# A change to a kernel

A Trainium2 kernel in Tile for eight cores. Each change is traced through the code before it is run; then its result is given, and at the end why.

## The inputs

From the reference program:

~~~python
kernel_name = 'mk_seq_preln_d1_jaxref_r4_29c9e0'
_drawn_inputs = setup_float32
def setup_float32(seed: int=0):
    np.random.seed(seed)
    _w = jnp.asarray
    def _L0_attn_setup():
        import jax, jax.numpy as jnp
        import numpy as np
        NUM_HEADS = 16
        def _l2_normalize_complex(z):
            n = jnp.sqrt(jnp.sum(jnp.abs(z) ** 2, axis=-1, keepdims=True))
            return z / n
        key = jax.random.key(0)
        k1, k2, k3, k4 = jax.random.split(key, 4)
        B, S, D = (4, 1024, 512)
        scale = 1.0 / np.sqrt(D)
        return {'x': jax.random.normal(k1, (B, S, D), dtype=jnp.float32), 'W_q': jax.random.normal(k2, (D, D), dtype=jnp.float32) * scale, 'W_kv': jax.random.normal(k3, (D, D), dtype=jnp.float32) * scale, 'W_o': jax.random.normal(k4, (D, D), dtype=jnp.float32) * scale}
    _L0_attn_in = _L0_attn_setup()
    def _L0_ffn_setup():
        import jax, jax.numpy as jnp
        import numpy as np
        B, S, H, I = (1, 64, 512, 1536)
        def _quantized_matmul(x, w, scale):
            wq = w.astype(jnp.float8_e4m3fn).astype(x.dtype)
            y = jnp.einsum('bsi,io->bso', x, wq)
            return y * scale
        key = jax.random.key(0)
        ks = jax.random.split(key, 7)
        return {'x': jax.random.normal(ks[0], (B, S, H), dtype=jnp.float32), 'gate_w': jax.random.normal(ks[1], (H, I), dtype=jnp.float32) * 0.02, 'up_w': jax.random.normal(ks[2], (H, I), dtype=jnp.float32) * 0.02, 'down_w': jax.random.normal(ks[3], (I, H), dtype=jnp.float32) * 0.02, 'gate_scale': jax.random.uniform(ks[4], (I,), dtype=jnp.float32, minval=0.5, maxval=1.5), 'up_scale': jax.random.uniform(ks[5], (I,), dtype=jnp.float32, minval=0.5, maxval=1.5), 'down_scale': jax.random.uniform(ks[6], (H,), dtype=jnp.float32, minval=0.5, maxval=1.5)}
    _L0_ffn_in = _L0_ffn_setup()
    _d = {'L0_attn_x': _L0_attn_in['x'], 'L0_attn_W_q': _L0_attn_in['W_q'], 'L0_attn_W_kv': _L0_attn_in['W_kv'], 'L0_attn_W_o': _L0_attn_in['W_o'], 'L0_ffn_gate_w': _L0_ffn_in['gate_w'], 'L0_ffn_up_w': _L0_ffn_in['up_w'], 'L0_ffn_down_w': _L0_ffn_in['down_w'], 'L0_ffn_gate_scale': _L0_ffn_in['gate_scale'], 'L0_ffn_up_scale': _L0_ffn_in['up_scale'], 'L0_ffn_down_scale': _L0_ffn_in['down_scale']}
    _x0 = _d['L0_attn_x']
    _d['L0_attn_x'] = jax.random.normal(jax.random.fold_in(jax.random.key(0), 1), (4, 512, 512), dtype=_x0.dtype)
    del _x0
    return _d
def setup_float32(seed=0):
    import zlib
    import numpy as np
    out = dict(_drawn_inputs(seed))
    spreads = {}
    factors = {}
    for name, (base, spread) in spreads.items():
        noise = np.random.default_rng([zlib.crc32(name.encode()), seed]).standard_normal(out[name].shape)
        drawn = base * np.exp(spread * noise) if base else spread * noise
        out[name] = jnp.asarray(drawn.astype(out[name].dtype))
    for name, factor in factors.items():
        out[name] = (out[name] * factor).astype(out[name].dtype)
    return out
def setup_inputs():
    return {k: jnp.asarray(v).astype(jnp.bfloat16) for k, v in setup_float32(0).items()}
~~~

## The kernel

This version passes the check below.

~~~python
import numpy as np
from concourse import mybir
from concourse.libnrt import (
    PhysicalAddress,
    get_dma_mask_from_physical,
    logical_to_physical_core_id,
)
BF = mybir.dt.bfloat16
F32 = mybir.dt.float32
U16 = mybir.dt.uint16
I32 = mybir.dt.int32
ACTF = mybir.ActivationFunctionType
ALU = mybir.AluOpType
AB = ("core_a", "core_b")
ALL = ("core_a", "core_b", "hbm")
E20 = float(np.exp(20.0))
def input_shard_spec():
    return {
        "L0_attn_x": (AB, "hbm", None),
        "L0_attn_W_q": ("hbm", AB),
        "L0_attn_W_o": (ALL, None),
        "L0_ffn_gate_w": ("hbm", AB),
        "L0_ffn_up_w": ("hbm", AB),
        "L0_ffn_down_w": (AB, "hbm"),
        "L0_ffn_down_scale": ("hbm",),
        "L0_ffn_up_scale": (AB,),
    }
def _bf16(a):
    import ml_dtypes
    return np.ascontiguousarray(a.astype(ml_dtypes.bfloat16))
def _constants():
    n = np.arange(32)
    re = np.zeros((32, 16))
    im = np.zeros((32, 16))
    g_rr = np.zeros((16, 32))
    g_ii = np.zeros((16, 32))
    g_x = np.zeros((16, 32))
    alt = (-1.0) ** n
    re[:, 0] = 1 / np.sqrt(32)
    im[:, 0] = alt / np.sqrt(32)
    g_rr[0] = 1 / 32
    g_ii[0] = alt / 32
    for j in range(1, 16):
        c = np.cos(2 * np.pi * j * n / 32)
        s = np.sin(2 * np.pi * j * n / 32)
        re[:, j] = np.sqrt(2 / 32) * c
        im[:, j] = -np.sqrt(2 / 32) * s
        g_rr[j] = c / 32
        g_ii[j] = -c / 32
        g_x[j] = -s / 32
    fwd = np.zeros((128, 128))
    for h in range(4):
        for r, m in enumerate((re, im)):
            fwd[h * 32 : h * 32 + 32, r * 64 + h * 16 : r * 64 + h * 16 + 16] = m
    inv = np.zeros((128, 3, 128))
    for h in range(4):
        for half in range(2):
            r = slice(half * 64 + h * 16, half * 64 + h * 16 + 16)
            for t, g in enumerate((g_rr, g_ii, g_x)):
                inv[r, t, h * 32 : h * 32 + 32] = g
    ones = np.kron(np.eye(8), np.ones((16, 16)))
    return _bf16(np.concatenate([np.eye(128), fwd, ones, inv.reshape(128, 384), np.triu(np.ones((128, 128))), np.ones((128, 128))], axis=1))
def _phys(arm, rank):
    lg = arm.logical - arm.logical % 8 + rank
    return logical_to_physical_core_id(lg, arm.node_id_4 & 1, trn_type="TRN2")
def _mask(arm, src, dst):
    return get_dma_mask_from_physical(_phys(arm, src), _phys(arm, dst))
def _send(cc, arm, dst, out_ap, in_ap, sem):
    pa = PhysicalAddress.from_phys(_phys(arm, dst), node_id=arm.node_id_4)
    cc.remote_dma(
        out_ap,
        in_ap,
        remote_sem=sem,
        pid=pa.pnc,
        routing_id=pa.rid,
        dma_engine_mask=_mask(arm, arm.logical % 8, dst),
    )
def kernel(tc, ins, outs):
    nc = tc.nc
    x_d, wq_d, wkv_d, wo_d = (ins["L0_attn_" + k] for k in ("x", "W_q", "W_kv", "W_o"))
    gw_d, uw_d, dw_d = (ins["L0_ffn_" + k] for k in ("gate_w", "up_w", "down_w"))
    gs_d, us_d, ds_d = (ins["L0_ffn_" + k] for k in ("gate_scale", "up_scale", "down_scale"))
    out = outs[0]
    const_d = nc.inline_tensor(_constants(), name="const_tab")
    ET = mybir.EngineType
    with (
        tc.sbuf_pool(name="w", bufs=1) as wp,
        tc.sbuf_pool(name="work", bufs=2) as sp,
        tc.psum_pool(name="pt", bufs=2) as pt,
        tc.psum_pool(name="pa", bufs=4) as pa,
        tc.psum_pool(name="po", bufs=1) as po,
        tc.manual_schedule(engines={ET.PE, ET.Activation, ET.DVE, ET.SP, ET.Pool}),
    ):
        qall, oall = (wp.tile([128, 8, 256], BF, name=n) for n in ("qall", "oall"))
        gall = [wp.tile([128, 8, 256], BF, name=f"gall{j}") for j in range(3)]
        uall = [wp.tile([128, 8, 256], BF, name=f"uall{j}") for j in range(3)]
        dall = wp.tile([128, 8, 768], BF, name="dall")
        carry = wp.tile([128, 4], F32, name="carry")
        yall = [wp.tile([128, 8, w], BF, name=f"yall{i}") for i, w in enumerate((512, 256, 256))]
        x_sb = wp.tile([128, 2, 512], BF, name="x_sb")
        const = wp.tile([128, 1024], BF, name="const")
        raw = {k: wp.tile([128, 768], BF, name="raw_" + k) for k in "gud"}
        wraw = {"q": wp.tile([128, 2, 128], BF, name="w_q"), "o": wp.tile([64, 512], BF, name="w_o")}
        wkv_sb = wp.tile([128, 4, 512], BF, name="wkv_sb")
        dsc = wp.tile([128, 256], BF, name="dsc")
        scl = wp.tile([12, 128], BF, name="scl")
        ush = wp.tile([128, 3], F32, name="ush")
        ush_raw = wp.tile([128, 3], BF, name="ush_raw")
        ident, fwd, ones = const[:, 0:128], const[:, 128:256], const[:, 256:384]
        upper, rest = const[:, 768:896], const[:, 768:1024]
        inv = const[:, 384:768].rearrange("p (t n) -> p t n", t=3)
        nc.sync.dma_start(out=x_sb[:, 0, :], in_=x_d[0, 0:128, :])
        nc.scalar.dma_start(out=const[:, 0:256], in_=const_d[:, 0:256])
        nc.sync.dma_start(out=x_sb[:, 1, :], in_=x_d[0, 128:256, :])
        nc.gpsimd.dma_start(out=wraw["q"][:], in_=wq_d[:, :].rearrange("(c p) d -> p c d", p=128))
        for q, h in ((nc.scalar, 0), (nc.sync, 1)):
            w = slice(h * 256, h * 256 + 256)
            q.dma_start(out=wkv_sb[:, :, w], in_=wkv_d[:, w].rearrange("(c p) d -> p c d", p=128))
        nc.gpsimd.dma_start(out=wraw["o"][:], in_=wo_d[:, :])
        nc.sync.dma_start(out=const[:, 256:1024], in_=const_d[:, 256:1024])
        nc.sync.dma_start(out=raw["g"][:].rearrange("p (k i) -> p k i", k=2), in_=gw_d[:, :].rearrange("(k p) i -> p k i", p=128))
        nc.sync.dma_start(out=raw["u"][:].rearrange("p (k i) -> p k i", k=2), in_=uw_d[:, :].rearrange("(k p) i -> p k i", p=128))
        nc.scalar.preload_act_table_set("natural_log_exp_and_others")
        warm = wp.tile([128, 512], BF, name="warm")
        zero = wp.tile([128, 4], F32, name="zero")
        eps = wp.tile([128, 1], F32, name="eps")
        nc.vector.memset(warm[:], 0.0)
        nc.vector.memset(zero[:], 0.0)
        nc.vector.memset(eps[:], 1e-5)
        scaled_eps = wp.tile([128, 1], F32, name="scaled_eps")
        ten = wp.tile([128, 1], F32, name="ten")
        nc.vector.memset(scaled_eps[:], 1e-5 * E20)
        nc.vector.memset(ten[:], 10.0)
        mhalf = wp.tile([128, 1], F32, name="mhalf")
        nc.vector.memset(mhalf[:], -0.5)
        def warmup(n, pool=po, tag="o1"):
            ps = pool.tile([128, 512], F32, tag=tag, name="warm_ps")
            for k in range(n):
                nc.tensor.matmul(ps[:], lhsT=warm[:, 0:128], rhs=warm[:], start=k == 0, stop=k == n - 1)
        warmup(6)
        cc_cm = tc.collective(
            replica_groups=[list(range(8))],
            shared_outs=[qall[:], oall[:], dall[:], carry[:], *(t[:] for t in (*gall, *uall, *yall))],
            sems=11,
        )
        with cc_cm as cc:
            def gather(dst, src, i):
                inc = cc.remote_dma_broadcast_einops(
                    dst, src, remote_sem=cc.sems[i], repeat="R p f -> S p R f"
                )
                cc.wait_inc(cc.sems[i], inc, acquire=[dst])
            st = wp.tile([128, 2, 6], F32, name="st1")
            mv = wp.tile([128, 2, 2], F32, name="mv1")
            rs = wp.tile([128, 2], F32, name="rs1")
            xn = wp.tile([128, 2, 512], BF, name="xn1")
            xnT = wp.tile([128, 4, 256], BF, name="xnT")
            def stats(i):
                nc.vector.bn_stats(out=st[:, i, :], in_=x_sb[:, i, :])
                nc.vector.bn_aggr(out=mv[:, i, :], in_=st[:, i, :])
                nc.scalar.activation(out=rs[:, i : i + 1], in_=mv[:, i, 1:2], func=ACTF.Ln, bias=eps[:])
                nc.scalar.activation(out=rs[:, i : i + 1], in_=rs[:, i : i + 1], func=ACTF.Exp, scale=-0.5)
            def apply(i):
                nc.vector.tensor_scalar(
                    out=xn[:, i, :], in0=x_sb[:, i, :], scalar1=mv[:, i, 0:1], scalar2=rs[:, i : i + 1],
                    op0=ALU.subtract, op1=ALU.mult,
                )
            def turn(i):
                ps = pt.tile([128, 4, 128], BF, tag="tp", name="tp")
                for k in range(4):
                    nc.tensor.transpose(ps[:, k, :], xn[:, i, k * 128 : (k + 1) * 128], ident)
                return ps
            wsh = {k: wp.tile([128, 256], BF, name="wsh_" + k) for k in wraw}
            def prep(k, tag, evac):
                if k == "o":
                    ps = po.tile([128, 4, 64], BF, tag=tag, name="ps_wo")
                    for m in range(4):
                        nc.tensor.transpose(ps[:, m, :], wraw[k][:, m * 128 : (m + 1) * 128], ident[0:64, 0:64])
                else:
                    ps = po.tile([128, 2, 2, 64], F32, tag=tag, name="ps_w")
                    for c in range(2):
                        nc.tensor.matmul(
                            ps[:, :, c, :],
                            lhsT=wraw[k][:, c, :],
                            rhs=fwd.rearrange("p (r f) -> p r f", r=2),
                            start=True,
                            stop=True,
                        )
                evac(out=wsh[k][:], in_=ps[:].rearrange("p a b -> p (a b)" if k == "o" else "p r c f -> p (r c f)"))
            wkvT = wp.tile([128, 4, 512], BF, name="wkvT")
            def prep_kv(m, evac):
                ps = pa.tile([128, 2, 2, 2, 64], F32, tag="acc", name="ps_w")
                for c in range(4):
                    nc.tensor.matmul(
                        ps[:, c // 2, :, c % 2, :],
                        lhsT=wkv_sb[:, c, m * 128 : (m + 1) * 128],
                        rhs=fwd.rearrange("p (r f) -> p r f", r=2),
                        start=True,
                        stop=True,
                    )
                evac(out=wkvT[:, m, :], in_=ps[:].rearrange("p a b c d -> p (a b c d)"))
            stats(0)
            expo = wp.tile([128, 128], BF, name="expo")
            nc.vector.tensor_scalar(out=expo[:], in0=ident, scalar1=99.5, scalar2=-100.0, op0=ALU.mult, op1=ALU.add)
            prep("q", "o0", nc.scalar.copy)
            gather(qall[:], wsh["q"][:], 1)
            nc.gpsimd.dma_start(out=raw["d"][:].rearrange("p (j n) -> p j n", j=3), in_=dw_d[:, :].rearrange("(j p) n -> p j n", p=128))
            nc.gpsimd.dma_start(out=dsc[:], in_=ds_d[:].unsqueeze(0).to_broadcast([128, 256]))
            nc.gpsimd.dma_start(out=scl[:], in_=gs_d[:].rearrange("(c p) -> c p", p=128))
            nc.gpsimd.dma_start(out=ush_raw[:], in_=us_d[:].rearrange("(j p) -> p j", p=128))
            warmup(1)
            nc.vector.bn_stats(out=st[:, 1, :], in_=x_sb[:, 1, :])
            nc.vector.bn_aggr(out=mv[:, 1, :], in_=st[:, 1, :])
            apply(0)
            nc.scalar.activation(out=rs[:, 1:2], in_=mv[:, 1, 1:2], func=ACTF.Ln, bias=eps[:])
            nc.scalar.activation(out=rs[:, 1:2], in_=rs[:, 1:2], func=ACTF.Exp, scale=-0.5)
            prep_kv(0, nc.scalar.copy)
            t0 = turn(0)
            apply(1)
            nc.vector.tensor_copy(out=xnT[:, :, 0:128], in_=t0[:])
            prep_kv(1, nc.scalar.copy)
            t1 = turn(1)
            nc.vector.tensor_copy(out=xnT[:, :, 128:256], in_=t1[:])
            prep_kv(2, nc.scalar.copy)
            prep_kv(3, nc.vector.tensor_copy)
            prep("o", "o0", nc.scalar.copy)
            gather(oall[:], wsh["o"][:], 2)
            qt = {k: [wp.tile([128, 768], BF, name=n + k) for n in ("ex_", "mg_", "t_", "q_")] for k in "gud"}
            dus = wp.tile([128, 768], BF, name="dus")
            def down_scales(j):
                if j == 0:
                    nc.vector.tensor_copy(out=ush[:], in_=ush_raw[:])
                nc.vector.tensor_scalar(
                    out=dus[:, j * 256 : (j + 1) * 256], in0=dsc[:], scalar1=ush[:, j : j + 1], scalar2=None, op0=ALU.mult
                )
            def quantize(k, step):
                ex, mg, t, q = qt[k]
                eng = nc.vector if k == "g" else nc.gpsimd
                if step == 0:
                    nc.vector.tensor_scalar(
                        out=ex[:].bitcast(U16), in0=raw[k][:].bitcast(U16), scalar1=0x7F80, scalar2=None, op0=ALU.bitwise_and
                    )
                elif step == 1:
                    nc.vector.tensor_scalar(
                        out=mg[:], in0=ex[:], scalar1=2.0**-6, scalar2=24.0, op0=ALU.max, op1=ALU.mult
                    )
                elif step == 2:
                    eng.tensor_tensor(out=t[:], in0=raw[k][:], in1=mg[:], op=ALU.add)
                elif step == 3:
                    o, a, b = q[:], t[:], mg[:]
                    if k != "d":
                        o = o.rearrange("p (j k i) -> p j k i", j=3, k=2)
                        a, b = (v.rearrange("p (k j i) -> p j k i", j=3, k=2) for v in (a, b))
                    eng.tensor_tensor(out=o, in0=a, in1=b, op=ALU.subtract)
                else:
                    eng.tensor_tensor(out=q[:], in0=q[:], in1=dus[:], op=ALU.mult)
            def gather_gu(j):
                inc = 0
                for dst, k in ((gall, "g"), (uall, "u")):
                    inc += cc.remote_dma_broadcast_einops(
                        dst[j][:], qt[k][3][:, j * 256 : (j + 1) * 256], remote_sem=cc.sems[4 + j], repeat="R p f -> S p R f"
                    )
                cc.wait_inc(cc.sems[4 + j], inc, acquire=[gall[j][:], uall[j][:]])
            def project(kind, g, r, st, banks):
                ps = banks[2 * g + r][:]
                st[r] = ps
                for k in range(4):
                    f0 = g * 256 + r * 128
                    lhsT = wkvT[:, k, f0 : f0 + 128] if kind == "kv" else qall[:, 2 * k + g, r * 128 : (r + 1) * 128]
                    nc.tensor.matmul(ps, lhsT=lhsT, rhs=xnT[:, k, :], start=k == 0, stop=k == 3)
            def square(st, r):
                st["sq", r] = sp.tile([128, 256], BF, tag=f"sq{r}", name="sq")
                nc.scalar.activation(out=st["sq", r][:], in_=st[r], func=ACTF.Square)
            def norm_sum(st):
                st["pn"] = pn = pt.tile([128, 256], F32, tag="tp", name="pn")
                for r in range(2):
                    nc.tensor.matmul(pn[:], lhsT=ones, rhs=st["sq", r][:], start=r == 0, stop=r == 1)
            def norm_ln(st):
                st["ln"] = sp.tile([128, 256], F32, tag="ln", name="ln")
                nc.scalar.activation(out=st["ln"][:], in_=st["pn"][:], func=ACTF.Ln)
            def norm_exp(st):
                st["rn"] = sp.tile([128, 256], F32, tag="rn", name="rn")
                nc.scalar.activation(out=st["rn"][:], in_=st["ln"][:], func=ACTF.Exp, scale=-0.5)
            ka, kb, qa, qb = {}, {}, {}, {}
            tot = wp.tile([128, 4], F32, name="tot")
            kn = [wp.tile([128, 2, 256], BF, name=f"kn{g}") for g in range(2)]
            csum = [wp.tile([128, 2, 256], BF, name=f"cs{g}") for g in range(2)]
            cs = {(g, i): csum[g][:, :, i * 128 : (i + 1) * 128] for g in range(2) for i in range(2)}
            qn = [wp.tile([128, 2, 256], BF, name=f"qn{g}") for g in range(2)]
            def keys(g, kv):
                for r in range(2):
                    nc.vector.scalar_tensor_tensor(
                        out=kn[g][:, r, :], in0=kv[r], scalar=1.0, in1=kv["rn"][:],
                        op0=ALU.mult, op1=ALU.mult, accum_out=tot[:, 2 * g + r : 2 * g + r + 1],
                    )
            qraw = wp.tile([128, 2, 128], BF, name="qraw")
            def queries(g, qp, i):
                tk = slice(i * 128, (i + 1) * 128)
                for r in range(2):
                    nc.vector.tensor_tensor(out=qn[g][:, r, tk], in0=qp[r][:, tk], in1=qp["rn"][:, tk], op=ALU.mult)
            def copy_queries(g, qp, r):
                nc.scalar.copy(out=qraw[:, r, :], in_=qp[r][:, 128:256])
            def finish_queries(g, qp):
                nc.gpsimd.tensor_tensor(
                    out=qn[g][:, :, 128:256], in0=qraw[:],
                    in1=qp["rn"][:, 128:256].unsqueeze(1).to_broadcast([128, 2, 128]), op=ALU.mult,
                )
            def scan(g):
                for r in range(2):
                    n = kn[g][:, r, 0:128]
                    nc.vector.tensor_tensor_scan(
                        out=cs[g, 0][:, r, :], data0=n, data1=n, initial=0.0, op0=ALU.add, op1=ALU.bypass
                    )
            quantize("u", 0)
            quantize("g", 0)
            quantize("u", 1)
            quantize("g", 1)
            def bank(pool, tag):
                return pool.tile([128, 256], F32, tag=tag, name="ps_p")
            kbanks = [bank(pa, "acc") for _ in range(4)]
            project("kv", 0, 0, ka, kbanks)
            square(ka, 0)
            project("kv", 0, 1, ka, kbanks)
            square(ka, 1)
            project("kv", 1, 0, kb, kbanks)
            square(kb, 0)
            project("kv", 1, 1, kb, kbanks)
            square(kb, 1)
            norm_sum(ka)
            norm_ln(ka)
            qbanks = [bank(po, "o0"), bank(po, "o1")]
            norm_sum(kb)
            norm_exp(ka)
            norm_ln(kb)
            project("q", 0, 0, qa, qbanks)
            square(qa, 0)
            norm_exp(kb)
            project("q", 0, 1, qa, qbanks)
            square(qa, 1)
            quantize("u", 2)
            quantize("u", 3)
            quantize("g", 2)
            quantize("g", 3)
            quantize("d", 0)
            knT = [wp.tile([128, 2, 128], BF, name="knT0"), wp.tile([128, 2, 2, 128], BF, name="knT1")]
            base = wp.tile([128, 2], F32, name="base")
            def turn_keys():
                ps = pt.tile([128, 3, 128], BF, tag="tp", name="ps_kt")
                for r in range(2):
                    nc.tensor.transpose(ps[:, r, :], kn[0][:, r, 128:256], ident)
                nc.tensor.transpose(ps[:, 2, 0:12], scl[:], ident[0:12, 0:12])
                return ps
            def turn_both():
                ps = pt.tile([128, 2, 2, 128], BF, tag="tp", name="ps_kt")
                for r in range(2):
                    for i in range(2):
                        nc.tensor.transpose(ps[:, r, i, :], kn[1][:, r, i * 128 : (i + 1) * 128], ident)
                return ps
            def busy(n):
                for k in range(n):
                    nc.tensor.matmul(kbanks[2][:], lhsT=warm[:, 0:128], rhs=warm[:, 0:256], start=k == 0, stop=k == n - 1)
            keys(0, ka)
            keys(1, kb)
            qbanks += [bank(pa, "acc"), bank(pa, "acc")]
            project("q", 1, 0, qb, qbanks)
            square(qb, 0)
            norm_sum(qa)
            norm_ln(qa)
            norm_exp(qa)
            project("q", 1, 1, qb, qbanks)
            square(qb, 1)
            kt1 = turn_both()
            nc.scalar.copy(out=knT[1][:], in_=kt1[:])
            busy(2)
            norm_sum(qb)
            norm_ln(qb)
            busy(2)
            sums1 = pt.tile([128, 2, 256], F32, tag="tp", name="sums1")
            for r in range(2):
                nc.tensor.matmul(sums1[:, r, :], lhsT=knT[1][:, r, 0, :], rhs=rest, start=True, stop=False)
                nc.tensor.matmul(sums1[:, r, 128:256], lhsT=knT[1][:, r, 1, :], rhs=upper, start=False, stop=True)
            kt0 = turn_keys()
            def all_sums(r):
                nc.scalar.activation(out=csum[1][:, r, :], in_=sums1[:, r, :], func=ACTF.Identity, bias=carry[:, 2 + r : 3 + r])
            def later_sums(r):
                nc.vector.tensor_scalar(
                    out=cs[0, 1][:, r, :], in0=sums[:, r, :], scalar1=base[:, r : r + 1], scalar2=None, op0=ALU.add
                )
            for arm in tc.SwitchCoreId([ET.Pool]):
                r = arm.logical % 8
                if r % 2 == 0:
                    _send(cc, arm, r + 1, carry[:], tot[:], cc.sems[3])
                    _send(cc, arm, r, carry[:], zero[:], cc.sems[3])
                m = _mask(arm, r - r % 2, r)
                cc.wait_inc(cc.sems[3], bin(m).count("1"), acquire=[carry[:]])
            gather_gu(0)
            gather_gu(1)
            scan(0)
            quantize("d", 1)
            queries(0, qa, 0)
            queries(0, qa, 1)
            for r in range(2):
                c = cs[0, 0][:, r, :]
                nc.vector.tensor_scalar(out=c, in0=c, scalar1=carry[:, r : r + 1], scalar2=None, op0=ALU.add)
            norm_exp(qb)
            all_sums(0)
            all_sums(1)
            quantize("d", 2)
            nc.gpsimd.tensor_copy(out=base[:], in_=cs[0, 0][:, :, 127])
            scT = wp.tile([128, 12], F32, name="scT")
            vT = [wp.tile([128, 2, 2, 128], BF, name=f"vT{i}") for i in range(2)]
            x1 = [wp.tile([128, 512], F32, name=f"x1_{i}") for i in range(2)]
            xn2T = [wp.tile([128, 4, 128], BF, name=f"xn2T{i}") for i in range(2)]
            wos, prods, vps = [[], []], {}, {}
            def products(i, g, engs):
                tk = slice(i * 128, (i + 1) * 128)
                pr = sp.tile([128, 2, 2, 128], BF, tag=f"pr{g}", name="pr")
                for a in range(2):
                    engs[a].tensor_tensor(
                        out=pr[:, a, :, :], in0=cs[g, i], in1=qn[g][:, a, tk].unsqueeze(1).to_broadcast([128, 2, 128]),
                        op=ALU.mult,
                    )
                prods[i, g] = pr
            def inverse(i, g):
                pr = prods[i, g]
                vps[i, g] = [pa.tile([128, 128], F32, tag="acc", name="ps_v") for _ in range(2)]
                for n, (a, b, t) in enumerate(((0, 0, 0), (0, 1, 2), (1, 0, 2), (1, 1, 1))):
                    for h in range(2):
                        rows = slice(h * 64, h * 64 + 64)
                        nc.tensor.matmul(
                            vps[i, g][h][:], lhsT=inv[rows, t, :], rhs=pr[rows, a, b, :], start=n == 0, stop=n == 3
                        )
            def evacuate_values(i, g, engs):
                for h in range(2):
                    engs[h](out=vT[i][:, h, g, :], in_=vps[i, g][h][:])
            def start_out(i, pool, tags, residual):
                wos[i] = [pool.tile([128, 256], F32, tag=tag, name="ps_o") for tag in tags]
                if residual:
                    for half, ps in enumerate(wos[i]):
                        w = slice(half * 256, half * 256 + 256)
                        nc.tensor.matmul(ps[:], lhsT=ident, rhs=x_sb[:, i, w], start=True, stop=False)
            def project_out(i, g, first, last):
                for half, ps in enumerate(wos[i]):
                    for h in range(2):
                        nc.tensor.matmul(
                            ps[:].rearrange("p (r f) -> p r f", r=4),
                            lhsT=vT[i][:, h, g, :],
                            rhs=oall[:].rearrange("p r (m f) -> p r m f", m=4)[:, 4 * half : 4 * half + 4, 2 * g + h, :],
                            start=first and h == 0,
                            stop=last and h == 1,
                        )
            def tiny(name, dt=F32):
                return sp.tile([128, 1], dt, tag=name, name=name)
            def rows2(i, h):
                return x1[i][:, h * 256 : h * 256 + 256] if i else wos[i][h][:]
            def stats2(i):
                st, mv = sp.tile([128, 2, 6], F32, tag="st", name="st"), sp.tile([128, 2], F32, tag="mv", name="mv")
                y, nb = tiny("y"), tiny("nb")
                for h in range(2):
                    nc.vector.bn_stats(out=st[:, h, :], in_=rows2(i, h))
                nc.vector.bn_aggr(out=mv[:], in_=st[:])
                if i == 0:
                    nc.scalar.activation(out=y[:], in_=mv[:, 1:2], func=ACTF.Ln, bias=scaled_eps[:], scale=E20)
                else:
                    nc.gpsimd.tensor_tensor(out=y[:], in0=mv[:, 1:2], in1=eps[:], op=ALU.add)
                    nc.gpsimd.tensor_tensor(out=y[:], in0=y[:], in1=mhalf[:], op=ALU.pow)
                return mv, y, nb
            def shift2(mv, y, nb):
                nc.vector.scalar_tensor_tensor(
                    out=nb[:], in0=mv[:, 0:1], scalar=-1.0, in1=y[:], op0=ALU.mult, op1=ALU.mult
                )
            def apply2(i, mv, y, nb):
                xn = sp.tile([128, 512], BF, tag="xn2", name="xn2")
                nc.vector.tensor_scalar(
                    out=xn[:, 0:256], in0=rows2(i, 0), scalar1=mv[:, 0:1], scalar2=y[:], op0=ALU.subtract, op1=ALU.mult
                )
                nc.scalar.activation(out=xn[:, 256:512], in_=rows2(i, 1), func=ACTF.Identity, bias=nb[:], scale=y[:])
                return xn
            def center(mv, y):
                xc = sp.tile([128, 512], BF, tag="xn2", name="xc")
                nmean = tiny("nb")
                nc.vector.tensor_scalar(out=nmean[:], in0=mv[:, 0:1], scalar1=-1.0, scalar2=None, op0=ALU.mult)
                for c0, c1 in ((0, 256), (256, 384)):
                    h = c0 // 256
                    nc.vector.tensor_scalar(
                        out=xc[:, c0:c1], in0=wos[0][h][:, c0 - 256 * h : c1 - 256 * h], scalar1=mv[:, 0:1], scalar2=None,
                        op0=ALU.subtract,
                    )
                diag0 = diagonal(y)
                nc.scalar.activation(out=xc[:, 384:512], in_=wos[0][1][:, 128:256], func=ACTF.Identity, bias=nmean[:])
                return xc, diag0
            def diagonal(y):
                d = sp.tile([128, 128], BF, tag="diag", name="diag")
                nc.scalar.activation(out=d[:], in_=expo[:], func=ACTF.Exp, scale=y[:], bias=ten[:])
                return d
            def scale_transpose(xc, d, engs, between):
                banks = []
                for h in range(2):
                    ps = pt.tile([128, 2, 128], F32, tag="tp", name="tp2")
                    banks.append(ps)
                    for k in range(2):
                        f0 = (2 * h + k) * 128
                        nc.tensor.matmul(ps[:, k, :], lhsT=xc[:, f0 : f0 + 128], rhs=d[:], start=True, stop=True)
                between()
                for h in range(2):
                    engs[h](out=xn2T[0][:, 2 * h : 2 * h + 2, :], in_=banks[h][:])
            def keep_residual(i):
                for h in range(2):
                    w = slice(h * 256, h * 256 + 256)
                    if i:
                        nc.vector.tensor_tensor(out=x1[i][:, w], in0=wos[i][h][:], in1=x_sb[:, i, w], op=ALU.add)
                    else:
                        nc.vector.tensor_copy(out=x1[i][:, w], in_=wos[i][h][:])
            def transpose2(i, xn, engs):
                for h in range(2):
                    ps = pt.tile([128, 2, 128], BF, tag="tp", name="tp2")
                    for k in range(2):
                        f0 = (2 * h + k) * 128
                        nc.tensor.transpose(ps[:, k, :], xn[:, f0 : f0 + 128], ident)
                    engs[h](out=xn2T[i][:, 2 * h : 2 * h + 2, :], in_=ps[:])
            fT = [wp.tile([128, 12, 128], BF, name=f"fT{i}") for i in range(2)]
            order = [(ab, j) for j in range(3) for ab in range(4)]
            def gate_up(i, pair, pool=pa, tags=("acc", "acc"), between=None):
                banks = []
                for wall, tag in zip((gall, uall), tags):
                    ps = pool.tile([128, 4, 128], F32, tag=tag, name="ps_f")
                    banks.append(ps)
                    for q in range(2):
                        ab, j = order[2 * pair + q]
                        for k in range(4):
                            h, kk = divmod(k, 2)
                            nc.tensor.matmul(
                                ps[:, q, :],
                                lhsT=wall[j][:, 2 * ab + h, kk * 128 : (kk + 1) * 128],
                                rhs=xn2T[i][:, k, :],
                                start=k == 0,
                                stop=k == 3,
                            )
                    if between:
                        between()
                        between = None
                return banks
            def activate(i, pair, banks):
                sg = sp.tile([128, 2, 128], BF, tag="sg", name="sg", bufs=3)
                for q in range(2):
                    ab, j = order[2 * pair + q]
                    c = 3 * ab + j
                    nc.scalar.activation(out=sg[:, q, :], in_=banks[0][:, q, :], func=ACTF.Silu, scale=scT[:, c : c + 1])
                nc.vector.tensor_tensor(
                    out=fT[i][:, 2 * pair : 2 * pair + 2, :], in0=banks[1][:, 0:2, :], in1=sg[:], op=ALU.mult
                )
            def ffn_in(i, pair):
                activate(i, pair, gate_up(i, pair))
            def down_step(i, ps, part, n):
                ab, j = order[n]
                if part is None:
                    o, rhs = ps[:].rearrange("p (h n) -> p h n", h=2), dall[:, 2 * ab : 2 * ab + 2, j * 256 : (j + 1) * 256]
                else:
                    c0 = j * 256 + part % 2 * 128
                    o, rhs = ps[:, 0:128], dall[:, 2 * ab + part // 2, c0 : c0 + 128]
                nc.tensor.matmul(o, lhsT=fT[i][:, n, :], rhs=rhs, start=n == 0, stop=n == 11)
            def down_bank(tag):
                return (pt if tag == "tp" else po).tile([128, 512], F32, tag=tag, name="ps_d")
            def down(i, tag, part=None):
                ps = down_bank(tag)
                for n in range(12):
                    down_step(i, ps, part, n)
                return ps
            def down_pair(i, tags):
                a, b = (down_bank(t) for t in tags)
                for n in range(10):
                    down_step(i, a, 0, n)
                for n in range(4):
                    down_step(i, b, 1, n)
                for n in range(10, 12):
                    down_step(i, a, 0, n)
                for n in range(4, 12):
                    down_step(i, b, 1, n)
                return a, b
            def residual(ps, i, n, c0, width):
                a = c0 - outs_at[n]
                nc.vector.tensor_tensor(
                    out=yall[n][:, 0, a : a + width], in0=ps[:, :width], in1=x1[i][:, c0 : c0 + width], op=ALU.add
                )
            outs_at = (0, 0, 256)
            def finish(pieces):
                for arm in tc.SwitchCoreId([ET.Pool, ET.SP]):
                    r = arm.logical % 8
                    for i, n, width, step in pieces:
                        w = slice(outs_at[n], outs_at[n] + width)
                        sem = cc.sems[8 + n]
                        if r:
                            for a in range(0, width, step):
                                _send(cc, arm, 0, yall[n][:, r, a : a + step], yall[n][:, 0, a : a + step], sem)
                        else:
                            inc = width // step * sum(bin(_mask(arm, k, 0)).count("1") for k in range(1, 8))
                            cc.wait_inc(sem, inc, acquire=[yall[n][:]])
                            nc.sync.dma_start(
                                out=out[:, :, :].rearrange("b (h i p) f -> p (b h) i f", h=2, i=2)[:, :, i, w],
                                in_=yall[n][:],
                            )
            both = (nc.scalar.copy, nc.vector.tensor_copy)
            act, dve = (nc.scalar.copy,) * 2, (nc.vector.tensor_copy,) * 2
            products(0, 0, (nc.vector, nc.vector))
            start_out(0, po, ("o0", "o1"), True)
            queries(1, qb, 0)
            inverse(0, 0)
            nc.scalar.copy(out=knT[0][:], in_=kt0[:, 0:2, :])
            for r in range(2):
                copy_queries(1, qb, r)
            evacuate_values(0, 0, act)
            finish_queries(1, qb)
            products(0, 1, (nc.vector, nc.vector))
            nc.vector.tensor_copy(out=scT[:], in_=kt0[:, 2, 0:12])
            sums = pt.tile([128, 2, 128], F32, tag="tp", name="sums")
            for r in range(2):
                nc.tensor.matmul(sums[:, r, :], lhsT=knT[0][:, r, :], rhs=upper, start=True, stop=True)
            inverse(0, 1)
            evacuate_values(0, 1, act)
            later_sums(0)
            later_sums(1)
            products(1, 1, (nc.vector, nc.vector))
            products(1, 0, (nc.gpsimd, nc.vector))
            project_out(0, 0, False, False)
            project_out(0, 1, False, True)
            inverse(1, 1)
            inverse(1, 0)
            evacuate_values(1, 1, act)
            ln0 = stats2(0)
            gather_gu(2)
            quantize("d", 3)
            start_out(1, pa, ("acc", "acc"), False)
            project_out(1, 1, True, False)
            xc0, diag0 = center(*ln0[:2])
            evacuate_values(1, 0, act)
            scale_transpose(xc0, diag0, (nc.vector.tensor_copy, nc.scalar.copy), lambda: down_scales(0))
            down_scales(1)
            down_scales(2)
            quantize("d", 4)
            gather(dall[:], qt["d"][3][:], 7)
            project_out(1, 0, False, True)
            nc.scalar.preload_act_table_set("silu_and_others")
            p0 = gate_up(0, 0, pt, ("tp", "tp"))
            p1 = gate_up(0, 1)
            keep_residual(1)
            ln1 = stats2(1)
            activate(0, 0, p0)
            keep_residual(0)
            activate(0, 1, p1)
            shift2(*ln1)
            xn1 = apply2(1, *ln1)
            p2 = gate_up(0, 2)
            activate(0, 2, p2)
            p3 = gate_up(0, 3, po, ("o0", "o1"))
            activate(0, 3, p3)
            p4 = gate_up(0, 4, between=lambda: transpose2(1, xn1, both))
            activate(0, 4, p4)
            ffn_in(0, 5)
            ffn_in(1, 0)
            d0 = down(0, "tp")
            ffn_in(1, 1)
            residual(d0, 0, 0, 0, 512)
            finish([(0, 0, 512, 512)])
            for p in range(2, 6):
                ffn_in(1, p)
            for part, ps in enumerate(down_pair(1, ("o0", "o1"))):
                residual(ps, 1, 1, part * 128, 128)
            for part in (2, 3):
                residual(down(1, "tp", part), 1, 2, part * 128, 128)
            finish([(1, 1, 256, 128), (1, 2, 256, 128)])
~~~

## The check

Each version is built for the chip and then run in the instruction-level simulator with its race detector on. The run must end, and the outputs must be finite and agree with the reference within bounds. A version can fail by a data race, a semaphore race, a deadlock, NaN or inf, wrong values, a read of memory that it has not written, or a refusal by the build. The simulator fills memory that was never written with NaN and refuses most reads of bytes that still belong to an earlier tile. Tile gives a tile its slot at its first write; tiles of one tag take their slots in the order in which the code first writes them, while other ready work may be reordered; a deadlock over slots is found when the kernel is built.

## Change 1, to the kernel above

~~~diff
--- before.py
+++ after.py
@@ -13,7 +13,6 @@
 ALU = mybir.AluOpType
 AB = ("core_a", "core_b")
 ALL = ("core_a", "core_b", "hbm")
-E20 = float(np.exp(20.0))
 def input_shard_spec():
     return {
         "L0_attn_x": (AB, "hbm", None),
@@ -127,10 +126,6 @@
         nc.vector.memset(warm[:], 0.0)
         nc.vector.memset(zero[:], 0.0)
         nc.vector.memset(eps[:], 1e-5)
-        scaled_eps = wp.tile([128, 1], F32, name="scaled_eps")
-        ten = wp.tile([128, 1], F32, name="ten")
-        nc.vector.memset(scaled_eps[:], 1e-5 * E20)
-        nc.vector.memset(ten[:], 10.0)
         mhalf = wp.tile([128, 1], F32, name="mhalf")
         nc.vector.memset(mhalf[:], -0.5)
         def warmup(n, pool=po, tag="o1"):
@@ -199,8 +194,6 @@
                     )
                 evac(out=wkvT[:, m, :], in_=ps[:].rearrange("p a b c d -> p (a b c d)"))
             stats(0)
-            expo = wp.tile([128, 128], BF, name="expo")
-            nc.vector.tensor_scalar(out=expo[:], in0=ident, scalar1=99.5, scalar2=-100.0, op0=ALU.mult, op1=ALU.add)
             prep("q", "o0", nc.scalar.copy)
             gather(qall[:], wsh["q"][:], 1)
             nc.gpsimd.dma_start(out=raw["d"][:].rearrange("p (j n) -> p j n", j=3), in_=dw_d[:, :].rearrange("(j p) n -> p j n", p=128))
@@ -438,8 +431,9 @@
                     for half, ps in enumerate(wos[i]):
                         w = slice(half * 256, half * 256 + 256)
                         nc.tensor.matmul(ps[:], lhsT=ident, rhs=x_sb[:, i, w], start=True, stop=False)
-            def project_out(i, g, first, last):
-                for half, ps in enumerate(wos[i]):
+            def project_out(i, g, first, last, halves=(0, 1)):
+                for half in halves:
+                    ps = wos[i][half]
                     for h in range(2):
                         nc.tensor.matmul(
                             ps[:].rearrange("p (r f) -> p r f", r=4),
@@ -459,7 +453,7 @@
                     nc.vector.bn_stats(out=st[:, h, :], in_=rows2(i, h))
                 nc.vector.bn_aggr(out=mv[:], in_=st[:])
                 if i == 0:
-                    nc.scalar.activation(out=y[:], in_=mv[:, 1:2], func=ACTF.Ln, bias=scaled_eps[:], scale=E20)
+                    nc.scalar.activation(out=y[:], in_=mv[:, 1:2], func=ACTF.Ln, bias=eps[:])
                 else:
                     nc.gpsimd.tensor_tensor(out=y[:], in0=mv[:, 1:2], in1=eps[:], op=ALU.add)
                     nc.gpsimd.tensor_tensor(out=y[:], in0=y[:], in1=mhalf[:], op=ALU.pow)
@@ -475,23 +469,18 @@
                 )
                 nc.scalar.activation(out=xn[:, 256:512], in_=rows2(i, 1), func=ACTF.Identity, bias=nb[:], scale=y[:])
                 return xn
-            def center(mv, y):
+            def center(mv, y, between_act, between_dve):
                 xc = sp.tile([128, 512], BF, tag="xn2", name="xc")
+                d = sp.tile([128, 128], BF, tag="diag", name="diag")
                 nmean = tiny("nb")
+                between_dve()
                 nc.vector.tensor_scalar(out=nmean[:], in0=mv[:, 0:1], scalar1=-1.0, scalar2=None, op0=ALU.mult)
-                for c0, c1 in ((0, 256), (256, 384)):
-                    h = c0 // 256
-                    nc.vector.tensor_scalar(
-                        out=xc[:, c0:c1], in0=wos[0][h][:, c0 - 256 * h : c1 - 256 * h], scalar1=mv[:, 0:1], scalar2=None,
-                        op0=ALU.subtract,
-                    )
-                diag0 = diagonal(y)
-                nc.scalar.activation(out=xc[:, 384:512], in_=wos[0][1][:, 128:256], func=ACTF.Identity, bias=nmean[:])
-                return xc, diag0
-            def diagonal(y):
-                d = sp.tile([128, 128], BF, tag="diag", name="diag")
-                nc.scalar.activation(out=d[:], in_=expo[:], func=ACTF.Exp, scale=y[:], bias=ten[:])
-                return d
+                nc.vector.tensor_scalar(out=xc[:, 0:256], in0=wos[0][0][:], scalar1=mv[:, 0:1], scalar2=None, op0=ALU.subtract)
+                between_act()
+                nc.scalar.activation(out=y[:], in_=y[:], func=ACTF.Exp, scale=-0.5)
+                nc.vector.tensor_scalar(out=d[:], in0=ident, scalar1=y[:], scalar2=None, op0=ALU.mult)
+                nc.scalar.activation(out=xc[:, 256:512], in_=wos[0][1][:], func=ACTF.Identity, bias=nmean[:])
+                return xc, d
             def scale_transpose(xc, d, engs, between):
                 banks = []
                 for h in range(2):
@@ -519,25 +508,24 @@
                     engs[h](out=xn2T[i][:, 2 * h : 2 * h + 2, :], in_=ps[:])
             fT = [wp.tile([128, 12, 128], BF, name=f"fT{i}") for i in range(2)]
             order = [(ab, j) for j in range(3) for ab in range(4)]
-            def gate_up(i, pair, pool=pa, tags=("acc", "acc"), between=None):
-                banks = []
-                for wall, tag in zip((gall, uall), tags):
-                    ps = pool.tile([128, 4, 128], F32, tag=tag, name="ps_f")
-                    banks.append(ps)
-                    for q in range(2):
-                        ab, j = order[2 * pair + q]
-                        for k in range(4):
-                            h, kk = divmod(k, 2)
-                            nc.tensor.matmul(
-                                ps[:, q, :],
-                                lhsT=wall[j][:, 2 * ab + h, kk * 128 : (kk + 1) * 128],
-                                rhs=xn2T[i][:, k, :],
-                                start=k == 0,
-                                stop=k == 3,
-                            )
-                    if between:
+            def gate_up(i, pair, pool=pa, tags=("acc", "acc"), between=None, halves=1):
+                banks = [pool.tile([128, 4, 128], F32, tag=tag, name="ps_f") for tag in tags]
+                n = 4 // halves
+                steps = [(q, b, k) for q in range(2) for c in range(halves) for b in range(2) for k in range(c * n, c * n + n)]
+                if halves == 1:
+                    steps.sort(key=lambda t: (t[1], t[0], t[2]))
+                for at, (q, b, k) in enumerate(steps):
+                    if between and at == 8:
                         between()
-                        between = None
+                    ab, j = order[2 * pair + q]
+                    h, kk = divmod(k, 2)
+                    nc.tensor.matmul(
+                        banks[b][:, q, :],
+                        lhsT=(gall, uall)[b][j][:, 2 * ab + h, kk * 128 : (kk + 1) * 128],
+                        rhs=xn2T[i][:, k, :],
+                        start=k == 0,
+                        stop=k == 3,
+                    )
                 return banks
             def activate(i, pair, banks):
                 sg = sp.tile([128, 2, 128], BF, tag="sg", name="sg", bufs=3)
@@ -630,16 +618,20 @@
             quantize("d", 3)
             start_out(1, pa, ("acc", "acc"), False)
             project_out(1, 1, True, False)
-            xc0, diag0 = center(*ln0[:2])
-            evacuate_values(1, 0, act)
-            scale_transpose(xc0, diag0, (nc.vector.tensor_copy, nc.scalar.copy), lambda: down_scales(0))
+            project_out(1, 0, False, True, halves=(0,))
+            xc0, diag0 = center(
+                *ln0[:2],
+                lambda: nc.scalar.copy(out=vT[1][:, 0, 0, :], in_=vps[1, 0][0][:]),
+                lambda: nc.vector.tensor_copy(out=vT[1][:, 1, 0, :], in_=vps[1, 0][1][:]),
+            )
+            scale_transpose(xc0, diag0, (nc.scalar.copy, nc.vector.tensor_copy), lambda: down_scales(0))
             down_scales(1)
             down_scales(2)
             quantize("d", 4)
             gather(dall[:], qt["d"][3][:], 7)
-            project_out(1, 0, False, True)
+            project_out(1, 0, False, True, halves=(1,))
             nc.scalar.preload_act_table_set("silu_and_others")
-            p0 = gate_up(0, 0, pt, ("tp", "tp"))
+            p0 = gate_up(0, 0, pt, ("tp", "tp"), halves=2)
             p1 = gate_up(0, 1)
             keep_residual(1)
             ln1 = stats2(1)
~~~

### Trace

1. Hunks, in order.
- `E20` and the tiles `scaled_eps`, `ten` and `expo` go, with their memsets and the `tensor_scalar` that fills `expo`.
- `project_out` gains `halves=(0, 1)`, which selects banks of `wos[i]`.
- `stats2(0)`: Ln now uses `bias=eps[:]` and no scale.
- `center` takes two callbacks, builds the diagonal `d` itself as `ident * y`, and does an in-place Exp on `y`; `diagonal` goes.
- `gate_up` gains `halves`, opens both banks first and reorders its matmuls.
- Main sequence: `evacuate_values(1, 0, act)` goes. Its two copies become callbacks of `center`. `project_out(1, 0, ...)` is split into half 0 before `center` and half 1 after the gather into `dall`. `scale_transpose` gets swapped engines, and `p0` uses `halves=2`.

2. Removed names. Is any still read? `E20` appeared in the `scaled_eps` memset and in the Ln of `stats2`; both are changed. `ten` and `expo` were read only by `diagonal`, which is removed, and its one caller inside `center` is rewritten. `eps` is still memset to 1e-5 and is used by `stats`. No dangling name remains.

3. Values of the new normalisation. Ln gives y = ln(var + 1e-5). Then `activation(out=y[:], in_=y[:], func=ACTF.Exp, scale=-0.5)` gives (var + 1e-5)^-0.5, the inverse deviation. `d` is `ident` times `y[:]` per partition. In `scale_transpose`, `lhsT=xc` with `rhs=d` gives xc transposed, with column t scaled by y[t]. The arithmetic is the intended one. `d` is BF in SBUF, `ident` is BF, and `y` is a [128, 1] F32 pointer scalar, which VectorE may take. Both Ln and Exp precede the preload of `silu_and_others`.

4. Order inside `center` for y. The Ln is issued in `stats2`, the Exp after `between_act()`, and the `tensor_scalar` that reads y after the Exp in program order. All are tile accesses, so the dependency is tracked. `nmean` is written before the Identity activation that reads it. `xc` columns 0:256 come from VectorE and 256:512 from ScalarE, so all 512 columns are written before the transposes.

5. PSUM reads in `center`. `wos[0][0]` is read by VectorE and `wos[0][1]` by ScalarE. They carry tags `o0` and `o1` of `po`, and PSUM tiles are padded to a bank, so these are two banks. No collision arises between the two.

6. `gate_up` with `halves=1`. n = 4; there are 16 steps, sorted by (b, q, k). Steps 0 to 7 are bank 0, with q = 0 then q = 1; steps 8 to 15 are bank 1. `between` fires at `at == 8`, between the banks, where the old loop fired it. Both tiles are now requested ahead of that, but a slot is given at first write, so `transpose2` keeps its place in the order.

7. `gate_up` with `halves=2`, the `p0` call. n = 2. For q = 0: bank 0 k 0,1; bank 1 k 0,1; bank 0 k 2,3; bank 1 k 2,3; then the same for q = 1. Could a start flag clear an open group? The Trainium skill's PSUM page says a first matmul clears the bits of its whole 2 KiB bank on the quadrants it writes. Bank 0 is opened for q = 1 only after its q = 0 group has had k = 3, and bank 1 likewise. The two tiles are 2 KiB each, one bank apiece. No partial sum is lost.

8. The split `project_out`. Who writes `vT[1]` before it is read? The function's operand is `lhsT=vT[i][:, h, g, :]`. By hand, in program order:
- `evacuate_values(1, 1, act)` writes `vT[1][:, 0, 1, :]` and `vT[1][:, 1, 1, :]`.
- `project_out(1, 1, True, False)` reads those two; good.
- `project_out(1, 0, False, True, halves=(0,))` has half = 0. Trip h = 0 reads `vT[1][:, 0, 0, :]`; trip h = 1 reads `vT[1][:, 1, 0, :]`.
- Only then `center(...)` runs. `between_dve` is `copy(out=vT[1][:, 1, 0, :], in_=vps[1, 0][1][:])` and `between_act` writes `vT[1][:, 0, 0, :]`.

9. Is there an earlier writer of g = 0 in `vT[1]`? The g = 0 rows are written by `evacuate_values(1, 0, ...)`, which the diff deletes, or by the two lambdas. The calls before are `evacuate_values(0, 0)`, `(0, 1)` and `(1, 1)`; the first two write `vT[0]`. So none exists.

10. Could scheduling put the copies first? Dependencies follow program order: the matmul comes first in the trace, so the later copy is a write after read and is made to wait for the matmul. `tc.manual_schedule` also lists PE, Activation and DVE. Nothing makes the matmul wait for a later copy. The lambdas are called inside `center`, after both matmuls were issued.

11. What do the bytes hold? `vT` tiles come from `wp` with `bufs=1`, each under its own name, and nothing earlier wrote the g = 0 slices; the tile holds its slot through its g = 1 writes. So the two matmuls read 128 unwritten columns twice per partition, filled with NaN. Were it let through, `wos[1][0]` would become NaN and spread through `keep_residual(1)` to the output.

12. Remaining places. `project_out(1, 0, halves=(1,))` follows `center`, so its reads are written. For `pa`, the (1,1) values release two slots before `wos[1]`, and `vps[1, 0]` is released by the callbacks before `p1` needs slots; no cycle shows. The early matmul waits on nothing from `center`.

13. Weighing. The one fault is certain on every schedule: half 0 of `project_out(1, 0)` reads `vT[1][:, :, 0, :]` before its first write. The cause is a read of unwritten memory, met at that matmul; NaN in later tiles is only its consequence. The forecast is a failure as a read of memory never written, with NaN reported instead as the lesser possibility.

Verdict before the run: it reads memory that it has not written, or goes out of bounds (chance of passing: 2 in 100).

### Result

The version read memory that it had not written, or went out of bounds.

~~~text
concourse.bass_interp.WorkerFailure: Worker process crashed during simulation: 2 (exit code 1), 4 (exit code 1), 6 (exit code 1)
Worker 2 raised RuntimeError: Attempt to read data for sbuf tensor vT1_1425 (id: 85) accessed memory that's uninitialized
(The other workers' errors are in this exception's `raised`, and on stderr.)
~~~

## Trying a fix

Steps 8 and 9 found this fault. The `vT1` of the message is the tile `vT[1]`, whose g = 0 slices the call with `halves=(0,)` reads before `center` fills them. A repair must put that call behind both callbacks; after `center` keeps the split.

~~~diff
--- before.py
+++ after.py
@@ -619,5 +619,4 @@
             start_out(1, pa, ("acc", "acc"), False)
             project_out(1, 1, True, False)
-            project_out(1, 0, False, True, halves=(0,))
             xc0, diag0 = center(
                 *ln0[:2],
@@ -625,4 +624,5 @@
                 lambda: nc.vector.tensor_copy(out=vT[1][:, 1, 0, :], in_=vps[1, 0][1][:]),
             )
+            project_out(1, 0, False, True, halves=(0,))
             scale_transpose(xc0, diag0, (nc.scalar.copy, nc.vector.tensor_copy), lambda: down_scales(0))
             down_scales(1)
~~~

Both g = 0 slices are now written inside `center` before either half of `project_out(1, 0, ...)` reads them. TensorE waits there for two copies that need only `inverse(1, 0)`, so no cycle arises. The banks of `wos[1]` keep their open groups, and no slot is added. What remains is a fault that the first one hid, in the Ln and Exp pair or in the reordered `gate_up`; by the trace both look sound. Chance of passing: 92 in 100.

The patched version passed the check.

The run confirms that with the call after `center` the check passes, with values within bounds; it was not run on a chip. The patch cures the fault and keeps the callbacks and the split. Half 0 is no longer issued ahead of `center`. Calling it inside `center`, after `between_act()`, would also put it behind both copies. The try's "must put that call behind both callbacks" is too strict: taking the two copies out of `center` and writing them ahead of the call would also give the read its writers. The forecast's "need only `inverse(1, 0)`" holds for data alone: in the written order of their engines both copies also stand behind instructions of `stats2(0)`.

## Why change 1 failed

The rule that decides the case is that a matmul's read of a tile needs a writer issued before it: Tile orders conflicting accesses by the written program, so a copy written later waits for the matmul and not the reverse. The check's statement makes a read of unwritten memory a failure, and the message reports one on `vT[1]`; the written order of the calls shows which read it is. Before the change, `evacuate_values(1, 0, act)` stood ahead of the undivided `project_out(1, 0, False, True)`.

By the code, a chip would accumulate whatever those SBUF bytes held into `wos[1][0]` (not run).

The trace in hindsight. Steps 8 to 10 decided it: the order of `project_out` and `center`, the absence of an earlier writer, and the write-after-read direction.

Step 11 is false in "read 128 unwritten columns twice per partition": the two matmuls read different slices, h = 0 and h = 1, of 128 columns each, so 256 unwritten columns per partition in all.

Step 12 closed the slot question with "no cycle shows" and no full count; the build and run of the patched version met no deadlock. That run also met no failure from the new diagonal or the reordered `gate_up`, though neither was tested alone.

To carry over. When a change moves a copy into a callback and splits the call that consumes it, place each piece in call order and check that every slice read, per index, has a writer issued earlier.
